# A change to a kernel

A Trainium2 kernel in raw Bass. Each change is traced through the code before it is run; then its result is given, and at the end why.

## The inputs

The reference program's inputs, by name, type and shape:

~~~text
x: float32 [16, 512, 128]
adj: float32 [512, 512]
L0_gnn_alpha_train: float32 [512]
L0_gnn_w: float32 [128, 128]
L0_gnn_d: float32 [128]
L0_gnn_fc_in_w: float32 [128, 128]
L0_gnn_fc_in_b: float32 [128]
L1_gnn_W1: float32 [128, 128]
L1_gnn_b1: float32 [128]
L1_gnn_W2: float32 [128, 128]
L1_gnn_b2: float32 [128]
~~~

## The kernel

This version passes the check below. Parts that the changes do not touch are left out, as marked.

~~~python
import numpy as np
import concourse.bass as bass
from concourse import mybir
from contextlib import ExitStack
F32 = mybir.dt.float32
ALU = mybir.AluOpType
ACT = mybir.ActivationFunctionType
AX = mybir.AxisListType
P = 128
N = 512
T = N // P
D = 128
B = 16
C = B * D
STEPS = 8
DT = 1.0 / STEPS
LEAF = 16
LEVELS = [32, 64, 128, 256, 512]
EPS = 2.0 ** -24
LN_EPS = 1e-5
TINY = 1e-34
BIG = 1024.0
CHUNKS = 24
SWEEPS = 4
SMALLEST = 1e-17
CHAIN = 4
UNROLL = 4
NEWTON = 9
INV = 7
# ... lines 30 to 54 left out
class Chain:
    def __init__(self, eng, sem):
        self.eng, self.sem, self.n = eng, sem, 0
    def __call__(self, ins):
        self.post(ins)
        self.sync()
    def post(self, ins):
        ins.then_inc(self.sem, 1)
        self.n += 1
    def sync(self):
        self.eng.wait_ge(self.sem, self.n)
    def restart(self):
        self.sync()
        self.eng.sem_clear(self.sem)
        self.n = 0
def take(eng, sem):
    eng.wait_ge(sem, 1)
    eng.sem_clear(sem)
def wide(ap, n):
    return ap.unsqueeze(2).broadcast_to([ap.shape[0], ap.shape[1], n])
def eig_gnn(nc, x, adj, alpha, w, d, fcw, fcb, W1, b1, W2, b2, consts, out, stop=99):
    ctx = ExitStack()
    with ctx:
        def sb(name, shape):
            return ctx.enter_context(nc.sbuf_tensor(name, shape, F32))
        def sem(name):
            return ctx.enter_context(nc.semaphore(name))
        ps = [ctx.enter_context(nc.psum_tensor(f"ps{i}", [P, N], F32)) for i in range(8)]
        ident = sb("ident", [P, P + 1])
        iota = sb("iota", [P, N])
        step = sb("step", [P, 2 * N])
# ... lines 86 to 91 left out
        before = sb("before", [P, T, N])
# ... lines 93 to 111 left out
        A = sb("A", [P, T, N])
        AsT = sb("AsT", [P, T, N])
        U = sb("U", [P, T, N])
        m1 = sb("m1", [P, T, N])
        m2 = sb("m2", [P, T, N])
        m3 = sb("m3", [P, T, N])
        drow = sb("drow", [P, N])
        erow = sb("erow", [P, N + 2])
        am = sb("am", [P, N + 8])
        qrow = sb("qrow", [P, N])
        small = sb("small", [P, 64])
        NL = N // LEAF
# ... lines 124 to 141 left out
        Vt = sb("Vt", [P, T, N])
        lam = sb("lam", [P, T])
        junk = sb("junk", [P, N])
        junk_a = sb("junk_a", [P, N])
# ... lines 146 to 161 left out
        s_col = sem("s_col")
        s_p = sem("s_p")
        s_row = sem("s_row")
        s_am = sem("s_am")
        s_xn = sem("s_xn")
        s_n2 = sem("s_n2")
        s_nrm = sem("s_nrm")
        s_au = sem("s_au")
        s_tv = sem("s_tv")
# ... lines 171 to 259 left out
        split = ctx.enter_context(nc.sbuf_tensor("split", [P, 4, 2 * T], BF16))
# ... lines 261 to 268 left out
        NPART = 3
        m1w = m1[:, :, :].rearrange("p t n -> p (t n)")
        lnv = sb("lnv", [P, 4, B])
        WG, WN, WNt, WX = (before[:, i, :].rearrange("p (a b) -> p a b", a=T) for i in range(T))
        WXt, WB, WBt, WS1 = (notafter[:, i, :].rearrange("p (a b) -> p a b", a=T) for i in range(T))
        WS2 = junk_a[:, :].rearrange("p (a b) -> p a b", a=T)
        WX1, WX2 = WG[:, :, :].rearrange("p a b -> p (a b)"), WN[:, :, :].rearrange("p a b -> p (a b)")
        feat = [m3[:, 0, :], m3[:, 1, :]]
        hid = [m3[:, 2, :], m3[:, 3, :]]
        def windows(b):
            wl = max(b, P)
            return [(w, wl, range(w // P, (w + wl) // P)) for w in range(0, N, wl)]
        def window(b, j):
            wl = max(b, P)
            w0 = j * P // wl * wl
            return slice(w0, w0 + wl)
        def while_leaves_left(eng, more, ready, sweep, after=None):
            left = eng.alloc_register("leaves_left")
            eng.wait_ge(ready, 1)
            eng.sem_clear(ready)
            with eng.Fori(0, CHUNKS):
                eng.reg_load(left, more[0:1, 0:1].bitcast(mybir.dt.int32))
                with eng.If_ne(left, 0):
                    with eng.Fori(0, SWEEPS):
                        sweep()
                    if after:
                        after()
                    take(eng, ready)
        am2 = Vt[:, :, :].rearrange("p t n -> p (t n)")[:, 0:N + 8]
        XN, AL, N2, NRM, NZ, SG, BETA, DLT, NDL, H2, R2, S, NKAP, NR2, INZ, RN = (small[:, i:i + 1] for i in range(16))
        QN = small[:, 24:25]
        ucol, ucol0, pcol, qc, qc2, uc2, acol, xcol, anext = (c4[:, i, :] for i in (0, 1, 2, 3, 4, 5, 6, 7, 8))
        @block.sync
        def _(sp):
            sp.dma_start(m1[:, :, :], adj.rearrange("(j p) n -> p j n", p=P)).then_inc(ld_adj, 16)
            n = 0
            for dst, name in ((ident[:, :], "c_ident"), (step[:, :], "c_step"), (iota[:, :], "c_iota"),
                              (leafsel[:, :], "c_leaf"), (base4[:, :, :], "c_base"), (own[:, :, :], "c_own"),
                              (sib[:, :, :], "c_sib"), (upper[:, :], "c_upper"), (lower[:, :], "c_lower"),
                              (eye[:, :, :], "c_eye"), (before[:, :, :], "c_before"), (notafter[:, :, :], "c_notafter")):
                src = consts[name]
                if len(dst.shape) == 3:
                    src = src.rearrange("p (a b) -> p a b", a=dst.shape[1])
                sp.dma_start(dst, src).then_inc(ld_c, 16)
            sp.dma_start(al4[:, :], alpha.rearrange("(j p) -> p j", p=P), allow_slow_non_contiguous=True).then_inc(ld_w, 16)
            for dst, src in ((dcol, d), (b1col, b1)):
                sp.dma_start(dst[:, :], src.rearrange("(p o) -> p o", o=1)).then_inc(ld_w, 16)
            for dst, src in ((fcb_r, fcb), (b2_r, b2)):
                sp.dma_start(dst[:, :], src.partition_broadcast(P)).then_inc(ld_w, 16)
            for dst, src in ((wmat, w), (fcw_s, fcw), (W1s, W1), (W2s, W2)):
                sp.dma_start(dst[:, :], src).then_inc(ld_w, 16)
            for j in range(T):
                sp.dma_start(xs[:, j, :].rearrange("p (b d) -> p b d", b=B),
                             x[:, j * P:(j + 1) * P, :].rearrange("b p d -> p b d")).then_inc(ld_x, 16)
            sp.wait_ge(s_adjfree, 2)
            sp.dma_start(m1[:, :, :], consts["c_below"].rearrange("p (a b) -> p a b", a=T)).then_inc(ld_t, 16)
            sp.dma_start(m2[:, :, :], consts["c_next"].rearrange("p (a b) -> p a b", a=T)).then_inc(ld_t, 16)
            if stop <= 2:
                sp.wait_ge(s_tri, 1)
                return
            sp.wait_ge(s_leaf, 1)
            sp.wait_ge(s_vz, 1)
            sp.wait_ge(s_zdone, 1)
            per = P // LEAF
            for b in range(NL):
                p0 = (b % per) * LEAF
                sp.dma_start(Vt[p0:p0 + LEAF, b // per, b * LEAF:(b + 1) * LEAF], Zq[b:b + 1, :, :]).then_inc(s_v, 16)
            for j in range(T):
                sp.dma_start(lam[:, j:j + 1], lamq[j * per:(j + 1) * per, :]).then_inc(s_v, 16)
            if stop <= 3:
                sp.wait_ge(s_v, 16 * (NL + T))
                return
            if stop <= 4:
                sp.wait_ge(s_vn, len(LEVELS))
                return
            for m in range(T):
                sp.wait_ge(s_y, m + 1)
                sp.dma_start(out[:, m * P:(m + 1) * P, :].rearrange("b p d -> p b d"),
                             xs[:, m, :].rearrange("p (b d) -> p b d", b=B)).then_inc(s_out, 16)
            sp.wait_ge(s_out, 16 * T)
        @block.tensor
        def _(pe):
# ... lines 351 to 358 left out
            for m in range(T):
# ... lines 360 to 362 left out
                last.then_inc(s_at, 1)
            def spread(bank, column, t=0):
                for j in range(t, T):
                    last = nc.tensor.transpose(bank[:, j * P:(j + 1) * P], column[:, j:j + 1].broadcast_to([P, P]),
                                               ident[:, 0:P])
                return last
            def spread_column(t):
                take(pe, s_col)
                spread(ps[0], acol, t).then_inc(s_row, 1)
            def spread_product(t):
                take(pe, s_p)
                spread(ps[1], pcol, t).then_inc(s_au, 1)
            pe.wait_ge(s_dg, 1)
            spread(ps[0], c4[:, 10, :]).then_inc(s_dr, 1)
# ... lines 377 to 417 left out
            pe.wait_ge(s_xe0, 2 * B)
            def euler(grp, piece):
                m, i = piece // 4, piece % 4
                if piece == 0:
# ... lines 422 to 449 left out
            def count_left():
                take(pe, s_left)
                nc.tensor.matmul(ps[0][0:1, 0:1], qs[:, 8:9], ones[0:NL, 0:1], start=True, stop=True).then_inc(s_leftp, 1)
# ... lines 453 to 596 left out
        def _(pool):
            if stop <= 2:
                return
            z = Chain(pool, s_z)
            ts, tt = nc.gpsimd.tensor_scalar, nc.gpsimd.tensor_tensor
            nc.gpsimd.memset(zt[:, :, :], 0.0).then_inc(s_rotd, 1)
            def sweep():
                take(pool, s_rot)
                for i in range(LEAF - 2, -1, -1):
                    sn, cs = rots[:, i, 0:1], rots[:, i, 1:2]
                    z.post(ts(zt[:, 0, :], Zq[:, i + 1, :], cs, None, ALU.mult))
                    z.post(ts(zt[:, 1, :], Zq[:, i, :], sn, None, ALU.mult))
                    z.post(ts(zt[:, 2, :], Zq[:, i, :], cs, None, ALU.mult))
                    z(ts(zt[:, 3, :], Zq[:, i + 1, :], sn, None, ALU.mult))
                    z.post(tt(Zq[:, i + 1, :], zt[:, 0, :], zt[:, 1, :], ALU.add))
                    z(tt(Zq[:, i, :], zt[:, 2, :], zt[:, 3, :], ALU.subtract))
                z.restart()
                nc.gpsimd.tensor_copy(zt[:, 0, 0:1], zt[:, 1, 0:1]).then_inc(s_rotd, 1)
            while_leaves_left(pool, more_g, s_moreg, sweep)
            nc.gpsimd.tensor_copy(zt[:, 2, 0:1], zt[:, 3, 0:1]).then_inc(s_zdone, 1)
        @block.scalar
        def _(act):
            def layernorm_scalar(done):
                for j in range(T):
                    act.wait_ge(s_lnc, done + j + 1)
                    nc.scalar.activation(m1w[:, :], hT[:, j * C:(j + 1) * C] if done else h[:, j, :],
                                         ACT.Square).then_inc(s_lnq, 1)
                    act.wait_ge(s_lnv, done + j + 1)
                    nc.scalar.activation(lnv[:, 1, :], lnv[:, 0, :], ACT.Sqrt).then_inc(s_lns, 1)
            act.wait_ge(s_dsq, 1)
            nc.scalar.activation(c4[:, 9, :], c4[:, 8, :], ACT.Sqrt).then_inc(s_sq, 1)
            def householder(t, odd):
                row_k = (am, am2)[odd]
                take(act, s_am)
                nc.scalar.activation(junk_a[:, t * P:N], row_k[:, t * P:N], ACT.Square, accum_out=XN).then_inc(s_xn, 1)
                take(act, s_n2)
                nc.scalar.activation(NRM, N2, ACT.Sqrt).then_inc(s_nrm, 1)
            act.wait_ge(ld_w, 16 * 9)
            nc.scalar.activation(c4[:, 13, :], al4[:, :], ACT.Exp, scale=-1.0).then_inc(s_exp, 1)
            act.wait_ge(s_ast, 1)
            for m in range(T):
                last = nc.scalar.activation(AsT[:, m, :], ps[1 + m][:, :], ACT.Copy)
            last.then_inc(s_at2, 1)
            for n in range(2 * B):
                b = n % B
                if n == 2 * B - 1:
                    nc.scalar.activation(junk_a[:, 0:1], ones[:, 0:1], ACT.Copy).then_inc(s_et, 1)
                act.wait_ge(s_xt0, n + 1)
                nc.scalar.activation(hT[:, b * N:(b + 1) * N], ps[2 + b % 4][:, :], ACT.Copy).then_inc(s_xe0, 1)
            def store_state(grp, piece):
                if piece % 4 == 3:
                    take(act, s_tb)
                    b = ((grp - 1) % 4) * 4 + piece // 4
                    nc.scalar.activation(hT[:, b * N:(b + 1) * N], ps[6 + (piece // 4) % 2][:, :],
                                         ACT.Copy).then_inc(s_et, 1)
                if piece == 15:
                    take(act, s_mb)
                    for m in range(T):
                        last = nc.scalar.activation(h[:, m, grp * N:(grp + 1) * N], ps[2 + m][:, :], ACT.Copy)
                    last.then_inc(s_eh, 1)
            for t in range(T):
                with act.Fori(0, 2):
                    for grp in range(4):
                        for piece in range(16):
                            householder(t, piece % 2)
                            store_state(grp, piece)
            layernorm_scalar(0)
            if stop <= 2:
                return
            def sweep():
                take(act, s_q1)
                nc.scalar.activation(qs[:, 1:2], qs[:, 0:1], ACT.Sqrt).then_inc(s_q1r, 1)
                for i in range(LEAF - 2, -1, -1):
                    take(act, s_qr)
                    nc.scalar.activation(qr[:, 1, i:i + 1], qr[:, 0, i:i + 1], ACT.Sqrt).then_inc(s_qrr, 1)
                    if i == LEAF - 8:
                        take(act, s_q2)
                        nc.scalar.activation(qs[:, 3:4], qs[:, 2:3], ACT.Sqrt).then_inc(s_q2r, 1)
            while_leaves_left(act, more_a, s_morea, sweep)
            if stop <= 3:
                return
            for li, b in enumerate(LEVELS):
                act.wait_ge(s_zzq, li + 1)
                nc.scalar.activation(rows[9][:, 1:N + 1], rows[4][:, 1:N + 1], ACT.Sqrt).then_inc(s_tau, 1)
                act.wait_ge(s_btp, li + 1)
                for i in range(T):
                    win = window(b, i)
                    last = nc.scalar.activation(m3[:, i, win], ps[i][:, win], ACT.Copy)
                last.then_inc(s_bt, 1)
                act.wait_ge(s_xq, li + 1)
# ... lines 687 to 693 left out
                for j in range(T):
                    win = window(b, j)
                    last = nc.scalar.activation(Vt[:, j, win], ps[j][:, win], ACT.Copy)
                last.then_inc(s_vn, 1)
            if stop <= 4:
# ... lines 699 to 719 left out
        def _(dve):
# ... lines 721 to 736 left out
            c(nc.vector.tensor_scalar(pos, deg, 0.0, None, ALU.is_gt))
            nc.vector.tensor_scalar(dmx, deg, TINY, None, ALU.max).then_inc(s_dsq, 1)
            dve.wait_ge(s_sq, 1)
            c(nc.vector.reciprocal(dis, dsq))
# ... lines 741 to 766 left out
            dve.wait_ge(s_as, 1)
            nc.vector.tensor_copy(junk[:, 0:1], ones[:, 0:1]).then_inc(s_adjfree, 2)
            dve.wait_ge(ld_w, 16 * 9)
            c(nc.vector.tensor_scalar(dcol[:, :], dcol[:, :], 0.0, 1.0, ALU.max, ALU.min))
            dve.wait_ge(s_wt, 1)
            c.post(nc.vector.tensor_copy(wT[:, :], ps[6][:, 0:P]))
# ... lines 773 to 786 left out
                                                 op0=ALU.mult, op1=ALU.add))
            for n in range(B):
                j, grp = n % T, n // T
                dve.wait_ge(s_h0, n + 1)
                nc.vector.tensor_tensor(h[:, j, grp * N:(grp + 1) * N].rearrange("p (b d) -> p b d", b=4),
                                        ps[2 + n % 4][:, :].rearrange("p (b d) -> p b d", b=4),
                                        fcb_r[:, :].unsqueeze(1).broadcast_to([P, 4, D]), ALU.add).then_inc(s_he0, 1)
            nc.vector.tensor_copy(junk[:, 0:1], ones[:, 0:1]).then_inc(s_eh, 1)
            dve.wait_ge(ld_t, 32)
            h_ = Chain(dve, s_tv)
            stt, ts, tt = nc.vector.scalar_tensor_tensor, nc.vector.tensor_scalar, nc.vector.tensor_tensor
            column = lambda tab, t, k: tab[:, t:T, bass.ds(k, 1)].rearrange("p j o -> p (j o)")
            def householder(t, kk, odd, last=False):
                c0 = P * t
                k = c0 + kk
                nk = k if last else k + 1
                u_row, u_before = ((am, am2), (am2, am))[odd]
                w = slice(c0, N)
                on = slice(t, T)
                def update_q(j):
                    h_.post(stt(out=A[:, j, w], in0=qrow[:, w], scalar=uc2[:, j:j + 1], in1=A[:, j, w],
                                op0=ALU.mult, op1=ALU.add))
                def update_u(j):
                    if j < T:
                        h_.post(stt(out=A[:, j, w], in0=u_before[:, w], scalar=qc2[:, j:j + 1], in1=A[:, j, w],
                                    op0=ALU.mult, op1=ALU.add))
                def product(j):
                    if j < T:
                        h_.post(stt(out=m3[:, j, w], in0=A[:, j, w], scalar=1.0, in1=u_row[:, w],
                                    op0=ALU.mult, op1=ALU.mult, accum_out=xcol[:, j:j + 1]))
                for j in range(t, T):
                    update_q(j)
                take(dve, s_row)
                tt(u_row[:, w], ps[0][:, w], step[:, bass.ds(N - 2 - kk, N - c0)], ALU.mult).then_inc(s_am, 1)
                h_.post(nc.vector.tensor_copy(drow[:, bass.ds(k, 1)], ps[0][:, bass.ds(k, 1)]))
                h_.post(nc.vector.tensor_copy(AL, ps[0][:, bass.ds(nk, 1)]))
                h_(tt(ucol0[:, on], acol[:, on], column(m1, t, k), ALU.mult))
                update_u(t)
                h_.post(ts(SG, AL, 0.0, -1.0, ALU.is_ge, ALU.mult))
                update_u(t + 1)
                take(dve, s_xn)
                h_(stt(out=H2, in0=AL, scalar=AL, in1=XN, op0=ALU.mult, op1=ALU.add))
                ts(N2, H2, TINY, None, ALU.max).then_inc(s_n2, 1)
                update_u(t + 2)
                update_u(t + 3)
                h_.post(ts(NZ, XN, 0.0, None, ALU.is_gt))
                h_(ts(INZ, XN, 0.0, None, ALU.is_equal))
                product(t)
                take(dve, s_nrm)
                h_(nc.vector.reciprocal(RN, NRM))
                product(t + 1)
                h_(stt(out=RN, in0=RN, scalar=N2, in1=NRM, op0=ALU.mult, op1=ALU.add))
                product(t + 2)
                h_(stt(out=BETA, in0=SG, scalar=0.5, in1=RN, op0=ALU.add, op1=ALU.mult))
                product(t + 3)
                h_(stt(out=DLT, in0=BETA, scalar=AL, in1=NZ, op0=ALU.subtract, op1=ALU.mult))
                h_(ts(NDL, DLT, -1.0, None, ALU.mult))
                stt(out=pcol[:, on], in0=column(A, t, nk), scalar=NDL, in1=xcol[:, on],
                    op0=ALU.mult, op1=ALU.add).then_inc(s_p, 1)
                h_.post(nc.vector.tensor_copy(u_row[:, bass.ds(k + 1, 1)], NDL))
                h_.post(stt(out=H2, in0=DLT, scalar=DLT, in1=XN, op0=ALU.mult, op1=ALU.add))
                h_.post(stt(out=ucol[:, on], in0=column(m2, t, k), scalar=NDL, in1=ucol0[:, on],
                            op0=ALU.mult, op1=ALU.add))
                h_(tt(erow[:, bass.ds(k, 1)], AL, DLT, ALU.add))
                h_.post(nc.vector.tensor_copy(column(U, t, k), ucol[:, on]))
                h_(tt(H2, H2, INZ, ALU.add))
                h_(nc.vector.reciprocal(R2, H2))
                h_(ts(NR2, R2, -2.0, None, ALU.mult))
                h_.post(ts(uc2[:, on], ucol[:, on], NR2, None, ALU.mult))
                take(dve, s_au)
                h_(stt(out=junk[:, w], in0=ps[1][:, w], scalar=1.0, in1=u_row[:, w],
                       op0=ALU.mult, op1=ALU.mult, accum_out=S))
                h_(ts(NKAP, S, R2, -1.0, ALU.mult, ALU.mult))
                h_.post(stt(out=qc[:, on], in0=ucol[:, on], scalar=NKAP, in1=pcol[:, on], op0=ALU.mult, op1=ALU.add))
                if last:
                    h_.restart()
                    return
                h_(stt(out=QN, in0=NDL, scalar=NKAP, in1=ps[1][:, bass.ds(k + 1, 1)], op0=ALU.mult, op1=ALU.add))
                h_.post(ts(qc2[:, on], qc[:, on], NR2, None, ALU.mult))
                h_(stt(out=anext[:, on], in0=uc2[:, on], scalar=QN, in1=column(A, t, k + 1), op0=ALU.mult, op1=ALU.add))
                stt(out=acol[:, on], in0=qc2[:, on], scalar=NDL, in1=anext[:, on],
                    op0=ALU.mult, op1=ALU.add).then_inc(s_col, 1)
                h_(stt(out=qrow[:, w], in0=u_row[:, w], scalar=NKAP, in1=ps[1][:, w], op0=ALU.mult, op1=ALU.add))
            for blank in (qrow[:, :], am2, uc2, qc2, acol):
                h_.post(nc.vector.memset(blank, 0.0))
            h_(nc.vector.tensor_copy(anext, column(A, 0, 0)))
            h_.restart()
            nc.vector.tensor_copy(acol, anext).then_inc(s_col, 1)
            for t in range(T):
                with dve.Fori(0, P if t < T - 1 else P - UNROLL, UNROLL) as kk:
                    for n in range(UNROLL):
                        householder(t, kk + n, n % 2)
                    h_.restart()
            for n in range(UNROLL):
                householder(T - 1, P - UNROLL + n, n % 2, n == UNROLL - 1)
            h_(nc.vector.memset(erow[:, N - 1:N + 2], 0.0))
            nc.vector.tensor_copy(junk[:, 0:1], ones[:, 0:1]).then_inc(s_tri, 1)
            if stop <= 2:
                return
            ln = Chain(dve, s_ln)
            per_batch = lambda ap: ap.rearrange("p (b d) -> p b d", b=B)
            def layernorm(j, done, a, b, centred, result):
                mean, var, sd = lnv[:, 2, :], lnv[:, 0, :], lnv[:, 1, :]
                if b is not None:
                    ln(nc.vector.tensor_tensor(centred, a, b, ALU.add))
                ln(nc.vector.tensor_reduce(mean, per_batch(centred), AX.X, ALU.add))
                ln(nc.vector.tensor_scalar(mean, mean, 1.0 / D, None, ALU.mult))
# ... lines 894 to 899 left out
                dve.wait_ge(s_lns, done + j + 1)
                ln(nc.vector.reciprocal(lnv[:, 3, :], sd))
                return nc.vector.tensor_tensor(per_batch(result), per_batch(centred), wide(lnv[:, 3, :], D), ALU.mult)
            dve.wait_ge(s_eh, 1)
            for j in range(T):
                ln(layernorm(j, 0, xs[:, j, :], h[:, j, :], h[:, j, :], xs[:, j, :]))
            q = Chain(dve, s_q)
            def magnitude(out, x):
                return nc.vector.scalar_tensor_tensor(out=out, in0=x, scalar=-1.0, in1=x, op0=ALU.mult, op1=ALU.max)
            U32 = mybir.dt.uint32
            R = NL
            nc.vector.memset(Vt[:, :, :], 0.0).then_inc(s_vz, 1)
            ae, dleaf, eleaf = m3[:, 0, :], m3[:, 1, :], m3[:, 2, :]
            q(magnitude(ae, erow[:, 0:N]))
            q.post(nc.vector.tensor_copy(dleaf, drow[:, :]))
            q(nc.vector.tensor_copy(eleaf, erow[:, 0:N]))
            q.post(nc.vector.memset(eleaf[:, LEAF - 1::LEAF], 0.0))
            q(nc.vector.tensor_tensor(dleaf[:, LEAF - 1:N - LEAF:LEAF], dleaf[:, LEAF - 1:N - LEAF:LEAF],
# ... lines 918 to 928 left out
            LEFT, REV, FWD, RF = S1(8), S1(9), S1(10), S1(11)
# ... lines 930 to 932 left out
            D_, E_ = Dq[:, 0:LEAF], Eq[:, 0:LEAF]
# ... lines 934 to 944 left out
            W_ = lambda i: qw[:, i, :]
# ... lines 946 to 948 left out
            V_ = lambda i: qr[:, i, 0:LEAF]
            at = lambda tab, i: qr[:, tab, i:i + 1]
            X, ROOT, RI, U_, NSG, MAG, TT, FF, PP, GT, BM, GG, EM, SE, INJ, ER = range(16)
# ... lines 952 to 965 left out
            def picked(acc, arr, onehot, scratch):
                q.post(stt(out=scratch, in0=arr, scalar=1.0, in1=onehot, op0=ALU.mult, op1=ALU.mult, accum_out=acc))
# ... lines 968 to 972 left out
            def two_by_two(n):
# ... lines 974 to 999 left out
                elif n == 6:
                    ts(S1(2), HN, TINY, None, ALU.max).then_inc(s_q2, 1)
                    q.post(tt(RZ, RZ, RT1, ALU.add))
                    q.post(ts(SC, CS, 0.0, 2.0, ALU.is_ge, ALU.mult))
# ... lines 1004 to 1038 left out
            def rotation(i):
# ... lines 1040 to 1056 left out
                SIN, COS = qraw[:, i, 0:1], qraw[:, i, 1:2]
# ... lines 1058 to 1070 left out
            def sweep():
# ... lines 1072 to 1097 left out
                q(tt(SG1, DIF, EL, ALU.mult))
                ts(S1(0), S1(0), TINY, None, ALU.max).then_inc(s_q1, 1)
                q.post(ts(SG1, SG1, 0.0, 2.0, ALU.is_ge, ALU.mult))
                q.post(ts(SG2, SG2, -1.0, None, ALU.add))
# ... lines 1102 to 1139 left out
            def count_left():
                nc.vector.tensor_copy(S1(62), S1(61)).then_inc(s_left, 1)
                take(dve, s_leftp)
                nc.vector.tensor_copy(more_a[:, :], ps[0][0:1, 0:1]).then_inc(s_morea, 1)
                nc.vector.tensor_copy(more_g[:, :], ps[0][0:1, 0:1]).then_inc(s_moreg, 1)
                nc.vector.tensor_copy(more_p[:, :], ps[0][0:1, 0:1]).then_inc(s_morep, 1)
                nc.vector.tensor_copy(more_d[:, :], ps[0][0:1, 0:1]).then_inc(s_mored, 1)
# ... lines 1147 to 1151 left out
            L = lambda i: lanes[:, i, :]
# ... lines 1153 to 1156 left out
            def own_value(dst, src):
                for j in range(T):
                    g.post(stt(out=junk[:, j * P:(j + 1) * P], in0=src[:, j * P:(j + 1) * P], scalar=1.0,
                               in1=ident[:, 0:P], op0=ALU.mult, op1=ALU.mult, accum_out=dst[:, j:j + 1]))
                g.sync()
            sg, ae2, u = qrow, am[:, 0:N], U_row
            ORG = small[:, 20:21]
            OWN, LOWOWN, OWNPEN = own_m[:, 0, :], own_m[:, 1, :], own_m[:, 2, :]
# ... lines 1165 to 1177 left out
            for li, b in enumerate(LEVELS):
# ... lines 1179 to 1192 left out
                g.sync()
                nc.vector.tensor_copy(small[:, 23:24], small[:, 22:23]).then_inc(s_z1, 1)
                dve.wait_ge(s_zr, li + 1)
                bl, bz, tol, tol2 = blk(0), blk(1), blk(2), blk(3)
# ... lines 1197 to 1240 left out
                g(ts(split[:, 3, 0:T], key4, BIG / 2, None, ALU.is_ge))
                nc.vector.tensor_copy(small[:, 23:24], small[:, 22:23]).then_inc(s_par, 1)
                dve.wait_ge(s_sr, li + 1)
                zs, ds, z2, zz, w, fl, cc, pv, tau = (row(i) for i in (0, 1, 2, 4, 5, 6, 7, 8, 9))
# ... lines 1245 to 1257 left out
                for n in range(CHAIN + 1):
# ... lines 1259 to 1276 left out
                    g(tt(fl, t1, pv, ALU.mult))
                nc.vector.tensor_copy(small[:, 23:24], small[:, 22:23]).then_inc(s_zzq, 1)
                dve.wait_ge(s_tau, li + 1)
                zsig, nss = row(5), row(8)
# ... lines 1281 to 1292 left out
                for r in range(T):
# ... lines 1294 to 1299 left out
                    g(tt(m2[:, r, most], m2[:, r, most], prod[:, most], ALU.subtract))
                nc.vector.tensor_copy(small[:, 23:24], small[:, 22:23]).then_inc(s_bm, 1)
                dall = row(12)
                g.post(tt(t1, after_of(7), after_of(7), ALU.mult))
# ... lines 1304 to 1309 left out
                g(tt(t1, t1, after_of(6), ALU.mult))
                g.post(tt(dall, t1, dp, ALU.add))
                g(tt(kp, kp, t2, ALU.mult))
                zf2, pen, dpen = row(2), row(3), row(4)
                g(tt(zsig, zsig, kp, ALU.mult))
                g.post(ts(pen, kp, -BIG, BIG, ALU.mult, ALU.add))
                if b < P:
                    tiles = lambda r: r.rearrange("p (q t) -> p q t", t=P)
                    over = lambda m: m.unsqueeze(1).broadcast_to([P, T, P])
                    g(tt(tiles(zsig), tiles(zsig), over(own[:, li, :]), ALU.mult))
                    g.post(tt(tiles(pen), tiles(pen), over(OWNPEN), ALU.add))
                g(tt(zf2, zsig, zsig, ALU.mult))
                g(tt(dpen, dall, pen, ALU.add))
                d4, act4, rho4, s24, nxt4 = (L(i) for i in range(9, 14))
                own_value(d4, dall)
                own_value(act4, kp)
                if b < P:
                    g(nc.vector.tensor_copy(each(t1), wide(rho, b)))
                    own_value(rho4, t1)
                else:
                    for j in range(T):
                        q_ = j * P // b
                        g.post(nc.vector.tensor_copy(rho4[:, j:j + 1], ae2[:, q_ * b + b // 2 - 1:q_ * b + b // 2]))
                for j in range(T):
                    win = window(b, j)
                    g.post(nc.vector.tensor_reduce(s24[:, j:j + 1], zf2[:, win], AX.X, ALU.add))
                    g(tt(m1[:, j, win], dpen[:, win], notafter[:, j, win], ALU.add))
                    g(nc.vector.tensor_reduce(nxt4[:, j:j + 1], m1[:, j, win], AX.X, ALU.min))
                last4, nlast, g4, h4, org4, t4, lo, hi, gR, gL = (L(i) for i in range(14, 24))
                F, Fp, a_, bb, H, Hp, neg, npos, q16, x1 = (L(i) for i in (24, 25, 26, 27, 28, 29, 30, 31, 32, 33))
                right, nright, nact, sum1, sum2 = (L(i) for i in range(34, 39))
                g(ts(last4, nxt4, BIG / 2, None, ALU.is_gt))
                g.post(ts(nlast, last4, -1.0, 1.0, ALU.mult, ALU.add))
                g(tt(g4, nxt4, d4, ALU.subtract))
                g.post(tt(x1, rho4, s24, ALU.mult))
                g(tt(g4, g4, nlast, ALU.mult))
                g.post(ts(nact, act4, -1.0, 1.0, ALU.mult, ALU.add))
                g(tt(x1, x1, last4, ALU.mult))
                g(tt(g4, g4, x1, ALU.add))
                g(tt(g4, g4, act4, ALU.mult))
                g(tt(g4, g4, nact, ALU.add))
                g(ts(h4, g4, 0.5, None, ALU.mult))
                wl = max(b, P)
                Dm = A[:, :, 0:wl]
                Rm = inv[:, :, 0:wl]
                def shifted(origin):
                    for j in range(T):
                        win = window(b, j)
                        g.post(stt(out=Dm[:, j, :], in0=dall[:, win], scalar=origin[:, j:j + 1], in1=pen[:, win],
                                   op0=ALU.subtract, op1=ALU.add))
                    g.sync()
                def secular(at, slope):
                    g(tt(Rm, Dm, wide(at, wl), ALU.subtract))
                    g(nc.vector.reciprocal(Rm, Rm))
                    for j in range(T):
                        g.post(stt(out=m2w[:, j, 0:wl], in0=Rm[:, j, :], scalar=1.0, in1=zf2[:, window(b, j)],
                                   op0=ALU.mult, op1=ALU.mult, accum_out=sum1[:, j:j + 1]))
                    g.sync()
                    if slope:
                        for j in range(T):
                            g.post(stt(out=m1[:, j, 0:wl], in0=Rm[:, j, :], scalar=1.0, in1=m2w[:, j, 0:wl],
                                       op0=ALU.mult, op1=ALU.mult, accum_out=sum2[:, j:j + 1]))
                        g.sync()
                        g.post(tt(Fp, sum2, rho4, ALU.mult))
                    g(tt(F, sum1, rho4, ALU.mult))
                    g(ts(F, F, 1.0, None, ALU.add))
                shifted(d4)
                secular(h4, False)
                g(ts(neg, F, 0.0, None, ALU.is_lt))
                g(tt(x1, nlast, act4, ALU.mult))
                g(tt(right, neg, x1, ALU.mult))
                g.post(ts(nright, right, -1.0, 1.0, ALU.mult, ALU.add))
                g(tt(neg, neg, right, ALU.subtract))
                g.post(tt(org4, right, nxt4, ALU.mult))
                g(tt(x1, nright, d4, ALU.mult))
                g.post(tt(org4, org4, x1, ALU.add))
                g(tt(neg, neg, right, ALU.subtract))
                g.post(tt(gR, right, g4, ALU.mult))
                g.post(tt(gL, nright, g4, ALU.mult))
                g(tt(lo, h4, neg, ALU.mult))
                g.post(tt(hi, lo, h4, ALU.add))
                g(stt(out=t4, in0=h4, scalar=0.5, in1=lo, op0=ALU.mult, op1=ALU.add))
                shifted(org4)
                for n in range(NEWTON):
                    secular(t4, True)
# ... lines 1395 to 1400 left out
                    g.post(tt(H, a_, bb, ALU.mult))
                    g(tt(x1, a_, nlast, ALU.mult))
                    g.post(tt(Fp, Fp, H, ALU.mult))
                    g(tt(x1, bb, x1, ALU.subtract))
                    g.post(tt(H, H, F, ALU.mult))
                    g(tt(x1, x1, F, ALU.mult))
                    g(tt(Hp, x1, Fp, ALU.add))
                    g.post(nc.vector.copy_predicated(lo, neg.bitcast(U32), t4))
                    g(nc.vector.reciprocal(Hp, Hp))
                    g.post(nc.vector.copy_predicated(hi, npos.bitcast(U32), t4))
                    g(tt(x1, H, Hp, ALU.mult))
                    g(tt(q16, hi, lo, ALU.subtract))
                    g.post(ts(q16, q16, 1.0 / 16, None, ALU.mult))
                    g(tt(x1, t4, x1, ALU.subtract))
                    g.post(tt(neg, q16, neg, ALU.mult))
                    g(tt(npos, q16, npos, ALU.mult))
                    g.post(tt(neg, hi, neg, ALU.subtract))
                    g(tt(npos, lo, npos, ALU.add))
                    g(tt(x1, x1, neg, ALU.min))
                    g(tt(t4, x1, npos, ALU.max))
                g(tt(x1, t4, act4, ALU.mult))
                g.post(tt(lam[:, :], org4, x1, ALU.add))
                g(stt(out=x1, in0=nact, scalar=BIG / 3, in1=x1, op0=ALU.mult, op1=ALU.add))
                g(tt(Rm, Dm, wide(x1, wl), ALU.subtract))
                g(nc.vector.reciprocal(Rm, Rm))
                for j in range(T):
                    win = window(b, j)
                    g(tt(m1[:, j, win], Rm[:, j, :], zsig[:, win], ALU.mult))
                    g.post(stt(out=m2w[:, j, 0:wl], in0=m1[:, j, win], scalar=1.0, in1=m1[:, j, win],
                               op0=ALU.mult, op1=ALU.mult, accum_out=sum1[:, j:j + 1]))
                g.sync()
                ts(L(29), sum1, TINY, None, ALU.max).then_inc(s_xq, 1)
                dve.wait_ge(s_xs, li + 1)
                g(nc.vector.reciprocal(sum2, L(30)))
                g(tt(sum2, sum2, act4, ALU.mult))
                for j in range(T):
                    win = window(b, j)
                    mine = slice(j * P, (j + 1) * P)
                    g(ts(m1[:, j, win], m1[:, j, win], sum2[:, j:j + 1], None, ALU.mult))
                    g(stt(out=m1[:, j, mine], in0=ident[:, 0:P], scalar=nact[:, j:j + 1], in1=m1[:, j, mine],
                          op0=ALU.mult, op1=ALU.add))
                nc.vector.tensor_copy(small[:, 23:24], small[:, 22:23]).then_inc(s_x, 1)
            if stop <= 4:
                return
            dve.wait_ge(s_vn, len(LEVELS))
            dve.wait_ge(s_wyp, 1)
# ... lines 1447 to 1449 left out
            for grp in range(T):
                g.post(stt(out=junk[:, grp * P:(grp + 1) * P], in0=ps[4][:, grp * P:(grp + 1) * P], scalar=1.0, in1=ident[:, 0:P],
                           op0=ALU.mult, op1=ALU.mult, accum_out=dg4[:, grp:grp + 1]))
            g.post(tt(WN, bank(4), four(upper[:, :]), ALU.mult))
            g(tt(WNt, bank(4), four(lower[:, :]), ALU.mult))
            g(ts(iv4, dg4, 0.0, None, ALU.is_equal))
            g(stt(out=iv4, in0=dg4, scalar=0.5, in1=iv4, op0=ALU.mult, op1=ALU.add))
            g(nc.vector.reciprocal(iv4, iv4))
            for grp in range(T):
                g.post(ts(WX[:, grp, :], ident[:, 0:P], iv4[:, grp:grp + 1], None, ALU.mult))
                g.post(ts(WXt[:, grp, :], ident[:, 0:P], iv4[:, grp:grp + 1], None, ALU.mult))
            g.restart()
            with dve.Fori(0, INV) as s:
# ... lines 1463 to 1471 left out
                g.restart()
            nc.vector.tensor_copy(small[:, 23:24], small[:, 22:23]).then_inc(s_wyi, 1)
            for n, grp in enumerate(reversed(range(T))):
                dve.wait_ge(s_q3, n + 1)
# ... lines 1476 to 1496 left out
_INS = ["x", "adj", "L0_gnn_alpha_train", "L0_gnn_w", "L0_gnn_d", "L0_gnn_fc_in_w", "L0_gnn_fc_in_b",
        "L1_gnn_W1", "L1_gnn_b1", "L1_gnn_W2", "L1_gnn_b2"]
STOP = 99
def kernel(**inputs):
# ... lines 1501 to 1504 left out
    for name in _INS:
        a = np.ascontiguousarray(inputs[name])
        arrays[f"in_{name}"] = a
        args.append(nc.dram_tensor(f"in_{name}", a.shape, mybir.dt.from_np(a.dtype), kind="ExternalInput").ap())
    for name, table in shape_constants().items():
        a = np.ascontiguousarray(table, dtype=np.float32)
        arrays[name] = a
        consts[name] = nc.dram_tensor(name, a.shape, F32, kind="ExternalInput").ap()
    out = nc.dram_tensor("out_0", (B, N, D), F32, kind="ExternalOutput").ap()
# ... lines 1514 to 1517 left out
~~~

## The check

Each version is built for the chip and then run in the instruction-level simulator with its race detector on. The run must end, and the outputs must be finite and agree with the reference within bounds. A version can fail by a data race, a semaphore race, a deadlock, NaN or inf, wrong values, a read of memory that it has not written, or a refusal by the build. The simulator fills memory that was never written with NaN and refuses most reads of bytes that still belong to an earlier tile.

## Change 1, to the kernel above

~~~diff
--- before.py
+++ after.py
@@ -294,9 +294,8 @@
                     if after:
                         after()
                     take(eng, ready)
-        am2 = Vt[:, :, :].rearrange("p t n -> p (t n)")[:, 0:N + 8]
         XN, AL, N2, NRM, NZ, SG, BETA, DLT, NDL, H2, R2, S, NKAP, NR2, INZ, RN = (small[:, i:i + 1] for i in range(16))
-        QN = small[:, 24:25]
+        KAP, AL2, XNI = (small[:, i:i + 1] for i in (24, 25, 26))
         ucol, ucol0, pcol, qc, qc2, uc2, acol, xcol, anext = (c4[:, i, :] for i in (0, 1, 2, 3, 4, 5, 6, 7, 8))
         @block.sync
         def _(sp):
@@ -625,10 +624,9 @@
                     nc.scalar.activation(lnv[:, 1, :], lnv[:, 0, :], ACT.Sqrt).then_inc(s_lns, 1)
             act.wait_ge(s_dsq, 1)
             nc.scalar.activation(c4[:, 9, :], c4[:, 8, :], ACT.Sqrt).then_inc(s_sq, 1)
-            def householder(t, odd):
-                row_k = (am, am2)[odd]
+            def householder(t):
                 take(act, s_am)
-                nc.scalar.activation(junk_a[:, t * P:N], row_k[:, t * P:N], ACT.Square, accum_out=XN).then_inc(s_xn, 1)
+                nc.scalar.activation(junk_a[:, t * P:N], am[:, t * P:N], ACT.Square, accum_out=XN).then_inc(s_xn, 1)
                 take(act, s_n2)
                 nc.scalar.activation(NRM, N2, ACT.Sqrt).then_inc(s_nrm, 1)
             act.wait_ge(ld_w, 16 * 9)
@@ -658,7 +656,7 @@
                 with act.Fori(0, 2):
                     for grp in range(4):
                         for piece in range(16):
-                            householder(t, piece % 2)
+                            householder(t)
                             store_state(grp, piece)
             layernorm_scalar(0)
             if stop <= 2:
@@ -796,89 +794,89 @@
             h_ = Chain(dve, s_tv)
             stt, ts, tt = nc.vector.scalar_tensor_tensor, nc.vector.tensor_scalar, nc.vector.tensor_tensor
             column = lambda tab, t, k: tab[:, t:T, bass.ds(k, 1)].rearrange("p j o -> p (j o)")
-            def householder(t, kk, odd, last=False):
-                c0 = P * t
-                k = c0 + kk
+            def householder(w0, kk, last=False):
+                t = w0 // P
+                k = w0 + kk
                 nk = k if last else k + 1
-                u_row, u_before = ((am, am2), (am2, am))[odd]
-                w = slice(c0, N)
+                w = slice(w0, N)
                 on = slice(t, T)
-                def update_q(j):
-                    h_.post(stt(out=A[:, j, w], in0=qrow[:, w], scalar=uc2[:, j:j + 1], in1=A[:, j, w],
-                                op0=ALU.mult, op1=ALU.add))
-                def update_u(j):
-                    if j < T:
-                        h_.post(stt(out=A[:, j, w], in0=u_before[:, w], scalar=qc2[:, j:j + 1], in1=A[:, j, w],
-                                    op0=ALU.mult, op1=ALU.add))
                 def product(j):
                     if j < T:
-                        h_.post(stt(out=m3[:, j, w], in0=A[:, j, w], scalar=1.0, in1=u_row[:, w],
+                        h_.post(stt(out=m3[:, j, w], in0=A[:, j, w], scalar=1.0, in1=am[:, w],
                                     op0=ALU.mult, op1=ALU.mult, accum_out=xcol[:, j:j + 1]))
-                for j in range(t, T):
-                    update_q(j)
+                def update_p(j):
+                    if j < T:
+                        h_.post(stt(out=A[:, j, w], in0=ps[1][:, w], scalar=uc2[:, j:j + 1], in1=A[:, j, w],
+                                    op0=ALU.mult, op1=ALU.add))
                 take(dve, s_row)
-                tt(u_row[:, w], ps[0][:, w], step[:, bass.ds(N - 2 - kk, N - c0)], ALU.mult).then_inc(s_am, 1)
-                h_.post(nc.vector.tensor_copy(drow[:, bass.ds(k, 1)], ps[0][:, bass.ds(k, 1)]))
+                h_.post(tt(am[:, w], ps[0][:, w], step[:, bass.ds(N - 2 - kk, N - w0)], ALU.mult))
                 h_.post(nc.vector.tensor_copy(AL, ps[0][:, bass.ds(nk, 1)]))
-                h_(tt(ucol0[:, on], acol[:, on], column(m1, t, k), ALU.mult))
-                update_u(t)
-                h_.post(ts(SG, AL, 0.0, -1.0, ALU.is_ge, ALU.mult))
-                update_u(t + 1)
+                h_(nc.vector.tensor_copy(drow[:, bass.ds(k, 1)], ps[0][:, bass.ds(k, 1)]))
+                tt(ucol0[:, on], acol[:, on], column(m1, t, k), ALU.mult).then_inc(s_am, 1)
+                h_.post(ts(AL2, AL, AL, TINY, ALU.mult, ALU.max))
+                h_.post(ts(SG, AL, 0.0, 0.5, ALU.is_ge, ALU.subtract))
+                product(t)
+                product(t + 1)
                 take(dve, s_xn)
-                h_(stt(out=H2, in0=AL, scalar=AL, in1=XN, op0=ALU.mult, op1=ALU.add))
-                ts(N2, H2, TINY, None, ALU.max).then_inc(s_n2, 1)
-                update_u(t + 2)
-                update_u(t + 3)
+                h_.sync()
+                tt(N2, AL2, XN, ALU.add).then_inc(s_n2, 1)
+                product(t + 2)
                 h_.post(ts(NZ, XN, 0.0, None, ALU.is_gt))
-                h_(ts(INZ, XN, 0.0, None, ALU.is_equal))
-                product(t)
+                h_(stt(out=XNI, in0=XN, scalar=0.0, in1=XN, op0=ALU.is_equal, op1=ALU.add))
                 take(dve, s_nrm)
-                h_(nc.vector.reciprocal(RN, NRM))
-                product(t + 1)
+                h_.post(nc.vector.reciprocal(RN, NRM))
+                product(t + 3)
+                h_.sync()
                 h_(stt(out=RN, in0=RN, scalar=N2, in1=NRM, op0=ALU.mult, op1=ALU.add))
-                product(t + 2)
-                h_(stt(out=BETA, in0=SG, scalar=0.5, in1=RN, op0=ALU.add, op1=ALU.mult))
-                product(t + 3)
-                h_(stt(out=DLT, in0=BETA, scalar=AL, in1=NZ, op0=ALU.subtract, op1=ALU.mult))
-                h_(ts(NDL, DLT, -1.0, None, ALU.mult))
+                h_(tt(BETA, SG, RN, ALU.mult))
+                h_(stt(out=NDL, in0=BETA, scalar=AL, in1=NZ, op0=ALU.add, op1=ALU.mult))
                 stt(out=pcol[:, on], in0=column(A, t, nk), scalar=NDL, in1=xcol[:, on],
                     op0=ALU.mult, op1=ALU.add).then_inc(s_p, 1)
-                h_.post(nc.vector.tensor_copy(u_row[:, bass.ds(k + 1, 1)], NDL))
-                h_.post(stt(out=H2, in0=DLT, scalar=DLT, in1=XN, op0=ALU.mult, op1=ALU.add))
-                h_.post(stt(out=ucol[:, on], in0=column(m2, t, k), scalar=NDL, in1=ucol0[:, on],
-                            op0=ALU.mult, op1=ALU.add))
-                h_(tt(erow[:, bass.ds(k, 1)], AL, DLT, ALU.add))
-                h_.post(nc.vector.tensor_copy(column(U, t, k), ucol[:, on]))
-                h_(tt(H2, H2, INZ, ALU.add))
-                h_(nc.vector.reciprocal(R2, H2))
+                h_.post(stt(out=H2, in0=NDL, scalar=NDL, in1=XNI, op0=ALU.mult, op1=ALU.add))
+                h_.post(nc.vector.tensor_copy(am[:, bass.ds(k + 1, 1)], NDL))
+                h_(stt(out=ucol[:, on], in0=column(m2, t, k), scalar=NDL, in1=ucol0[:, on],
+                       op0=ALU.mult, op1=ALU.add))
+                h_.post(nc.vector.reciprocal(R2, H2))
+                h_.post(tt(erow[:, bass.ds(k, 1)], AL, NDL, ALU.subtract))
+                h_(nc.vector.tensor_copy(column(U, t, k), ucol[:, on]))
                 h_(ts(NR2, R2, -2.0, None, ALU.mult))
                 h_.post(ts(uc2[:, on], ucol[:, on], NR2, None, ALU.mult))
                 take(dve, s_au)
-                h_(stt(out=junk[:, w], in0=ps[1][:, w], scalar=1.0, in1=u_row[:, w],
+                if last:
+                    h_.sync()
+                    return
+                h_(stt(out=junk[:, w], in0=ps[1][:, w], scalar=1.0, in1=am[:, w],
                        op0=ALU.mult, op1=ALU.mult, accum_out=S))
-                h_(ts(NKAP, S, R2, -1.0, ALU.mult, ALU.mult))
-                h_.post(stt(out=qc[:, on], in0=ucol[:, on], scalar=NKAP, in1=pcol[:, on], op0=ALU.mult, op1=ALU.add))
-                if last:
-                    h_.restart()
-                    return
-                h_(stt(out=QN, in0=NDL, scalar=NKAP, in1=ps[1][:, bass.ds(k + 1, 1)], op0=ALU.mult, op1=ALU.add))
+                h_.post(tt(KAP, S, NR2, ALU.mult))
+                update_p(t)
+                h_.sync()
+                h_.post(stt(out=qc[:, on], in0=ucol[:, on], scalar=KAP, in1=pcol[:, on], op0=ALU.mult, op1=ALU.add))
+                update_p(t + 1)
+                h_.sync()
                 h_.post(ts(qc2[:, on], qc[:, on], NR2, None, ALU.mult))
-                h_(stt(out=anext[:, on], in0=uc2[:, on], scalar=QN, in1=column(A, t, k + 1), op0=ALU.mult, op1=ALU.add))
-                stt(out=acol[:, on], in0=qc2[:, on], scalar=NDL, in1=anext[:, on],
+                update_p(t + 2)
+                update_p(t + 3)
+                h_.sync()
+                stt(out=acol[:, on], in0=qc2[:, on], scalar=NDL, in1=column(A, t, k + 1),
                     op0=ALU.mult, op1=ALU.add).then_inc(s_col, 1)
-                h_(stt(out=qrow[:, w], in0=u_row[:, w], scalar=NKAP, in1=ps[1][:, w], op0=ALU.mult, op1=ALU.add))
-            for blank in (qrow[:, :], am2, uc2, qc2, acol):
-                h_.post(nc.vector.memset(blank, 0.0))
+                for j in range(t, T):
+                    h_.post(stt(out=A[:, j, w], in0=am[:, w], scalar=qc2[:, j:j + 1], in1=A[:, j, w],
+                                op0=ALU.mult, op1=ALU.add))
+                h_.sync()
             h_(nc.vector.tensor_copy(anext, column(A, 0, 0)))
             h_.restart()
             nc.vector.tensor_copy(acol, anext).then_inc(s_col, 1)
-            for t in range(T):
-                with dve.Fori(0, P if t < T - 1 else P - UNROLL, UNROLL) as kk:
+            for w0 in range(0, N, P // 2):
+                if w0 % P:
+                    h_(nc.vector.memset(am[:, w0 - P // 2:w0], 0.0))
+                    h_.restart()
+                final = w0 == N - P // 2
+                with dve.Fori(0, P // 2 - (UNROLL if final else 0), UNROLL) as kk:
                     for n in range(UNROLL):
-                        householder(t, kk + n, n % 2)
+                        householder(w0, kk + n)
                     h_.restart()
             for n in range(UNROLL):
-                householder(T - 1, P - UNROLL + n, n % 2, n == UNROLL - 1)
+                householder(w0, P // 2 - UNROLL + n, n == UNROLL - 1)
             h_(nc.vector.memset(erow[:, N - 1:N + 2], 0.0))
             nc.vector.tensor_copy(junk[:, 0:1], ones[:, 0:1]).then_inc(s_tri, 1)
             if stop <= 2:
@@ -1337,7 +1335,7 @@
                     g(nc.vector.tensor_reduce(nxt4[:, j:j + 1], m1[:, j, win], AX.X, ALU.min))
                 last4, nlast, g4, h4, org4, t4, lo, hi, gR, gL = (L(i) for i in range(14, 24))
                 F, Fp, a_, bb, H, Hp, neg, npos, q16, x1 = (L(i) for i in (24, 25, 26, 27, 28, 29, 30, 31, 32, 33))
-                right, nright, nact, sum1, sum2 = (L(i) for i in range(34, 39))
+                right, nright, nact, sum1, sum2, far = (L(i) for i in range(34, 40))
                 g(ts(last4, nxt4, BIG / 2, None, ALU.is_gt))
                 g.post(ts(nlast, last4, -1.0, 1.0, ALU.mult, ALU.add))
                 g(tt(g4, nxt4, d4, ALU.subtract))
@@ -1353,9 +1351,10 @@
                 Dm = A[:, :, 0:wl]
                 Rm = inv[:, :, 0:wl]
                 def shifted(origin):
+                    g(stt(out=far, in0=nact, scalar=-BIG / 3, in1=origin, op0=ALU.mult, op1=ALU.add))
                     for j in range(T):
                         win = window(b, j)
-                        g.post(stt(out=Dm[:, j, :], in0=dall[:, win], scalar=origin[:, j:j + 1], in1=pen[:, win],
+                        g.post(stt(out=Dm[:, j, :], in0=dall[:, win], scalar=far[:, j:j + 1], in1=pen[:, win],
                                    op0=ALU.subtract, op1=ALU.add))
                     g.sync()
                 def secular(at, slope):
@@ -1419,8 +1418,7 @@
                     g(tt(x1, x1, neg, ALU.min))
                     g(tt(t4, x1, npos, ALU.max))
                 g(tt(x1, t4, act4, ALU.mult))
-                g.post(tt(lam[:, :], org4, x1, ALU.add))
-                g(stt(out=x1, in0=nact, scalar=BIG / 3, in1=x1, op0=ALU.mult, op1=ALU.add))
+                g(tt(lam[:, :], org4, x1, ALU.add))
                 g(tt(Rm, Dm, wide(x1, wl), ALU.subtract))
                 g(nc.vector.reciprocal(Rm, Rm))
                 for j in range(T):
~~~

### Trace

1. The diff, hunk by hunk:
 - `am2` (a view of `Vt`) and `QN` go; `KAP, AL2, XNI` become `small` columns 24, 25, 26.
 - ACT's `householder(t)` always squares `am[:, t*P:N]`; its call drops the parity.
 - DVE's `householder` takes `w0` (multiples of 64), uses one row `am`, computes products earlier, and updates `A` inside the step by `update_p` from `ps[1]` and then by `am`. `s_am` moves to the `ucol0` instruction. `qrow`, `INZ` and `NKAP` are no longer written here.
 - The blanking memsets go; the loop is eight blocks of 64 with a memset of `am[:, w0-64:w0]` on odd blocks.
 - `far = L(39)` is new; `shifted` subtracts `far`; the later `BIG / 3` shift of `x1` goes.

2. Trip counts. ACT runs 4 × 2 × 4 × 16 = 512 calls. DVE runs seven blocks of 64, then `Fori(0, 60, 4)` with 60 calls, then four: 448 + 60 + 4 = 512. After the Python loop `w0` is 448, so the last four are k = 508 to 511 and `last` falls on k = 511. With `t = w0 // P`, DVE changes t after every 128 calls, as ACT does. The spreads on PE cover banks from column t*128, which contains `w0:N`. The main PE step loop is left out but is not altered, and the handshake order `s_col, s_row, s_am, s_xn, s_n2, s_nrm, s_p, s_au` is kept.

3. Does `s_am` still mean that `am` has landed? `h_.post(tt(am[:, w], ...))` is followed by the `AL` post and by `h_(... drow ...)`, whose `sync` waits for all three. Only then is `tt(ucol0 ...)` issued, carrying `s_am`. So `am` is complete before ACT starts. `ucol0` itself is not in the chain, but its completion raises `s_am`, ACT answers by `s_xn`, and DVE takes that before `ucol` reads `ucol0`. Ordered.

4. Does ACT read stale or unwritten `am` in odd blocks? At w0 = 64, ACT reads `am[:, 0:512]` while DVE writes 64:512. The line `h_(nc.vector.memset(am[:, w0 - P // 2:w0], 0.0))` zeros 0:64, after DVE has taken the last `s_xn`, so ACT's earlier read is over. At w0 = 128 ACT reads 128:512, all written. At w0 = 448 the memset covers 384:448 and ACT reads 384:512. The sum is right in each case.

5. Mask bounds: `bass.ds(N - 2 - kk, N - w0)`. First trip: 510 + 512 = 1022, inside 1024. At w0 = 64, kk = 0: 510 + 448 = 958. At the last, kk = 63: 447 + 64 = 511. The start depends on the column relative to `w0`, and `kk` is relative to `w0` too, so the same mask results. `am[:, k + 1]` reaches 512, inside N + 8.

6. Scalars. `AL2 = max(AL*AL, TINY)` and `SG` read `AL` after the `drow` sync. `h_.sync()` after `take(dve, s_xn)` covers `AL2` before `N2 = AL2 + XN`. SG is now +0.5 or -0.5, RN is twice the norm, BETA is sign × norm, and `NDL = (BETA + AL) * NZ` equals the old negated DLT. `erow = AL - NDL` matches. `XNI = (XN == 0) + XN` gives H2 = 1 when XN is zero, so the reciprocal stays finite; at k = 510 and 511 NDL is 0 and H2 is 1.

7. VectorE's in-order queue does not protect a read after write; the Trainium skill's Vector engine page says a wait is needed. Each chain is therefore checked. H2 and `ucol` are synced before `R2`; `R2` before `NR2`; `NR2` before `uc2`; `uc2` by the sync after the S reduction, ahead of `update_p`. `KAP` is synced before `qc`, `qc` before `qc2`, and `qc2` with every `update_p` before `acol`. `xcol` from `product(t + 3)` is synced before RN is rescaled, hence before `pcol`. The `am[:, k + 1]` copy is synced by the `ucol` call before S reads `am`. All close.

8. After `acol` raises `s_col`, the posts that rewrite `A[:, j, w]` follow without a wait, while `acol` reads `column(A, t, k + 1)`. Is that write-after-read a race? Both run on VectorE, a strict FIFO, and the Vector page says that after an op the next does not start until the pipe empties, which means the earlier inputs have been consumed; the stale-data warning there concerns reads of fresh writes. The read of four elements precedes the overwrite. It closes. The same form stands in the printed `lam` / `x1` pair that the change removes, which fits this reading. The posts end in `h_.sync()`, so the next `product` reads finished `A`.

9. PSUM. All `ps[1]` reads (`S`, `update_p`) are synced before `s_col`, and PE rewrites `ps[1]` only after the next `s_p`. The three `ps[0]` reads are synced before `s_am`, well ahead of the `s_col` that lets PE refill bank 0. So PE and DVE never share a bank in time. Each `stt` has one PSUM input, `ps[1]`, with SBUF as the other, which is within the limit of one PSUM tensor input.

10. Algebra of the update. Old: A += uc2·(p − κu) + qc2·u, with qc = p − κu. New: KAP = S·NR2 = −2κ, so qc = p − 2κu, and A += uc2·p + qc2·u. Expanding, both give −2/h·(u pᵀ + p uᵀ − 2κ u uᵀ). The next column is `A[k+1] + uc2·p[k+1] + qc2·NDL`, since u[k+1] is NDL. Columns left of `w0` are no longer updated, but `am` is zero or excluded there, so no later product uses them.

11. Removed initial values. `uc2` and `qc2` are now written before their first read in each step. `acol` is filled by `tensor_copy(acol, anext)`, all four columns, and `anext` by the copy before it. `qrow` returns later as `sg`; lines that fill it are left out. `last` now ends by `sync` rather than `restart`: the count continues in the same `h_` object, so the following `h_` memset of `erow` waits for the right value. About 35 increments a step, 140 per group of four, are cleared by `restart` in the loops.

12. `shifted`. For active lanes `nact` is 0, so `far` equals origin. For inactive lanes Dm gains 341.3, giving about 341 or more, never near 0 for modest eigenvalues; at `h4` = 0.5 the reciprocal is finite. In the final use `x1 = t4*act4` is 0 there, and `sum2*act4` wipes the lane before the identity is added. `lam` stays `d4`. `g(...)` orders `far` before its readers, and `x1` is synced before `Rm`. Lines 1395 to 1400 of the Newton body are left out; F is nearer 1 on inactive lanes than before, which adds no visible zero. `lanes` is declared in left-out lines, so whether index 39 exists, or is free, is not shown.

13. Weighing. No printed line yields an unordered access, a lost signal or a changed value. The riskiest new access is the ACT read of `am[:, t*P:w0]` in odd blocks, closed by the memset of `am[:, w0 - P // 2:w0]`; next is the rewrite of `A` behind `acol`, closed by queue order. What remains open is unseen: the size of `lanes` and the fill of `qrow`. The forecast is a pass.

Verdict before the run: it passes the check (chance of passing: 82 in 100).

### Result

The version failed with a data race.

~~~text
RaceCondition: Single-core race (core 0)
WRITE(A) without proper synchronization with prior op READ(A) which is DVE instruction #108, but this WRITE is only synchronized with DVE instructions through #107.
Prior Instruction I-7129 : DVE TensorScalarPtr wait:S[s_tv]>=31 out=[dt.float32@c4_set+24:[[64, 128], [1, 4]]] in=[dt.float32@c4_set+16:[[64, 128], [1, 4]], dt.float32@small_set+8:[[64, 128], [1, 1]], dt.float32@A_set:R[DVE_tmp_7094][[2048, 128], [512, 4]]] op0=AluOpType.mult reverse0=False op1=AluOpType.add reverse1=False apply_transpose=False is_tensor_scalar_addr=False is_scalar_tensor_tensor=True is_tensor_tensor_scan=False negate_second_output=False  update:S[s_col]++1
Current Instruction I-7130 : DVE TensorScalarPtr out=[dt.float32@A_set:[[2048, 128], [1, 512]]] in=[dt.float32@am_set:[[520, 128], [1, 512]], dt.float32@c4_set+16:[[64, 128], [1, 1]], dt.float32@A_set:[[2048, 128], [1, 512]]] op0=AluOpType.mult reverse0=False op1=AluOpType.add reverse1=False apply_transpose=False is_tensor_scalar_addr=False is_scalar_tensor_tensor=True is_tensor_tensor_scan=False negate_second_output=False  update:S[s_tv]++1
~~~

## Trying a fix

The prior op is the `acol` instruction, DVE #108. It waits for `s_tv` at 31, the count of the first step's posts ahead of it, reads `column(A, t, k + 1)` and raises only `s_col`. The current op is the first closing update of `A[:, j, w]`, with j = 0. It raises `s_tv` but waits for nothing, so it is ordered only through #107. Step 8 saw this pair and wrongly let queue order close it. Change 1 set it off by making `acol` read `A` instead of `anext`. A repair must complete the column read before the update starts. Copying into `anext` within `h_` does so without making the update wait for PE's `s_row`. The `pcol` instruction also reads `A` outside the chain, but `take(dve, s_au)` precedes `update_p`, so it needs no mending.

~~~diff
--- before.py
+++ after.py
@@ -858,5 +858,6 @@
                 update_p(t + 3)
                 h_.sync()
-                stt(out=acol[:, on], in0=qc2[:, on], scalar=NDL, in1=column(A, t, k + 1),
+                h_(nc.vector.tensor_copy(anext[:, on], column(A, t, k + 1)))
+                stt(out=acol[:, on], in0=qc2[:, on], scalar=NDL, in1=anext[:, on],
                     op0=ALU.mult, op1=ALU.add).then_inc(s_col, 1)
                 for j in range(t, T):
~~~

The `A` column is now read by a chained copy whose completion is awaited before `acol` and the updates. The next write of `anext` follows `s_row`, which PE raises after `s_col`, so its old reader is ordered. The count grows from 35 to 36 a step, 144 between restarts, below the old 160. Values are unchanged. The remaining risk is a hidden fault in the later eigenvalue part, such as the size of `lanes` or the fill of `qrow`, both unseen. Chance of passing: 85 in 100.

The patched version passed the check.

The run confirms that, for this check, the read of `column(A, t, k + 1)` had to be complete before `A` is overwritten; the patched version was not run on a chip. The patch cures this and keeps the rest of the change, giving up the direct read by `acol` for one more awaited copy. No other place to mend shows. "35 to 36 a step" and 144 hold for t = 0 only; later tiles post fewer.

## Why change 1 failed

By the message, an overwrite needs the earlier read's completion, and the detector does not count queue order for this pair. Before the change, `h_(stt(out=anext[:, on], ...))` read the column and waited. Whether a chip is harmed is not shown by these runs. The Trainium skill's Vector engine page measures stale reads after writes, which is another order of accesses than this one, and calls the drain no data-visibility fence.

The trace in hindsight. Step 8 named the exact pair and closed it wrongly: "the next does not start until the pipe empties". It used half of the Vector engine page, which adds that the drain is a start-to-start gap, not a data-visibility fence, and that a next op which is not held starts earlier. Queue order was taken for what the detector accepts. `acol` raises `s_col` only, and no later post is awaited on `s_tv` before the first update of `A`, so no `h_.sync()` covers its read in time.

Step 8 also leaned on the removed `lam` / `x1` pair, a real unsynced overwrite that passed. There the read and write of `x1` have the same pattern; here a strided column meets a full row. Likely that difference matters, but no line or message settles it, so it was no support.

Step 7 checked reads after writes only. Step 13's "No printed line yields an unordered access" falls with step 8. The unseen points that it left open, the size of `lanes` and the fill of `qrow`, did not stop the patched version.

To carry over. When a VectorE instruction that signals another engine's semaphore takes over a read that used to be waited for, check whether the next writes of that buffer are ordered after its completion, for example by a wait on a semaphore it raises or by a wait on another engine's answer to that signal, as `s_au` does for `pcol`. Queue order or the drain alone did not close this overwrite for the check.
